# A change to a kernel

A Trainium2 kernel in raw Bass. Each change is traced through the code before it is run; then its result is given, and at the end why.

## The inputs

The reference program's inputs, by name, type and shape:

~~~text
x: float32 [8, 512, 256]
cond_1024: float32 [8, 256]
mask_BxS_bk1: bool [8, 512]
L0_cond_Wq: float32 [256, 256]
L0_cond_bq: float32 [256]
L0_cond_Wk: float32 [256, 256]
L0_cond_bk: float32 [256]
L0_cond_Wv: float32 [256, 256]
L0_cond_bv: float32 [256]
L0_cond_Wo: float32 [256, 256]
L0_cond_bo: float32 [256]
L0_cond_Wln1: float32 [256, 512]
L0_cond_bln1: float32 [512]
L0_cond_Wln2: float32 [256, 512]
L0_cond_bln2: float32 [512]
L0_cond_W1: float32 [256, 1024]
L0_cond_b1: float32 [1024]
L0_cond_W2: float32 [1024, 256]
L0_cond_b2: float32 [256]
L1_cond_W_mod: float32 [256, 1536]
L1_cond_b_mod: float32 [1536]
L1_cond_W_qkv: float32 [256, 3072]
L1_cond_W_out: float32 [1024, 256]
L1_cond_b_out: float32 [256]
L1_cond_W1: float32 [256, 1024]
L1_cond_b1: float32 [1024]
L1_cond_W2: float32 [1024, 256]
L1_cond_b2: float32 [256]
L2_cond_qkv_w: float32 [768, 256]
L2_cond_qkv_b: float32 [768]
L2_cond_proj_w: float32 [256, 256]
L2_cond_proj_b: float32 [256]
L2_cond_fc1_w: float32 [1024, 256]
L2_cond_fc1_b: float32 [1024]
L2_cond_fc2_w: float32 [256, 1024]
L2_cond_fc2_b: float32 [256]
L2_cond_ada_w: float32 [1536, 256]
L2_cond_ada_b: float32 [1536]
L3_cond_norm1_w: float32 [256]
L3_cond_norm1_b: float32 [256]
L3_cond_norm2_w: float32 [256]
L3_cond_norm2_b: float32 [256]
L3_cond_adaln1_W: float32 [256, 768]
L3_cond_adaln1_b: float32 [768]
L3_cond_adaln2_W: float32 [256, 768]
L3_cond_adaln2_b: float32 [768]
L3_cond_in_proj_W: float32 [256, 1024]
L3_cond_conv_w: float32 [512, 1, 4]
L3_cond_conv_b: float32 [512]
L3_cond_x_proj_W: float32 [512, 80]
L3_cond_dt_proj_W: float32 [16, 512]
L3_cond_dt_proj_b: float32 [512]
L3_cond_A_log: float32 [512, 32]
L3_cond_Dp: float32 [512]
L3_cond_out_proj_W: float32 [512, 256]
L3_cond_w1: float32 [256, 384]
L3_cond_w2: float32 [256, 384]
L3_cond_w3: float32 [384, 256]
~~~

## The kernel

This version passes the check below. Parts that the changes do not touch are left out, as marked.

~~~python
import concourse.bass as bass
from concourse import mybir
import math
from contextlib import ExitStack
from dataclasses import dataclass
FP32 = mybir.dt.float32
FP32R = mybir.dt.float32r
BF16 = mybir.dt.bfloat16
U8 = mybir.dt.uint8
ALU = mybir.AluOpType
ACT = mybir.ActivationFunctionType
AX = mybir.AxisListType
P = 128
B, T, D = 8, 512, 256
TT = T // P
DC = D // P
H = 16
GH = 4
NG = H // GH
# ... lines 20 to 22 left out
Q_PART = (0, 0, 1, 1, 0, 2)
K_PART = (0, 1, 0, 1, 2, 0)
# ... lines 25 to 29 left out
IC = DI // P
NS = 32
DTR = D // 16
NJ = 2
HB = P // NJ
DTL = NS
TAPS = 4
HID = (int(2 / 3 * 2 * D) + 63) // 64 * 64
HC = HID // P
# ... lines 39 to 45 left out
        self.of = dict(zip(names, pool))
        self.each, self.batch = dict(each), 0
    def __getitem__(self, name):
        return self.of[name]
    def at(self, name, n):
        return self.of[name], self.batch * self.each.get(name, 0) + n
# ... lines 52 to 57 left out
        self.end = [end for _, end, _ in regions]
# ... lines 59 to 122 left out
        self.S, self.ident, self.half, self.eps = S, ident, half, eps
# ... lines 124 to 127 left out
        self.xn = sb("ln_xn", [P, TT, D], FP32)
# ... lines 129 to 131 left out
    def stats(self, nc, dve, x, n):
        S = self.S
        for t in range(TT):
            nc.vector.bn_stats(self.st[:, n, t, :], x[:, t, :]).then_inc(S["stats"], 1)
        dve.wait_ge(*S.at("stats", TT * (n + 1)))
        for t in range(TT):
            nc.vector.bn_aggr(self.mv[:, n, t, :], self.st[:, n, t, :]).then_inc(S["aggr"], 1)
    def scaled(self, nc, dve, x, n):
        S = self.S
        dve.wait_ge(*S.at("rstd", n + 1))
        if n or S.batch:
            dve.wait_ge(*S.at("hT_filled", DC * n))
        for t in range(TT):
            nc.vector.tensor_scalar(self.xn[:, t, :], x[:, t, :], self.mv[:, n, t, 0:1], self.rs[:, n, t:t + 1],
                                    ALU.subtract, ALU.mult).then_inc(S["xn"], 1)
    def gpsimd(self, nc, pool, n):
        S = self.S
        pool.wait_ge(*S.at("aggr", TT * (n + 1)))
        nc.gpsimd.tensor_scalar(self.ve[:, n, :], self.mv[:, n, :, 1], self.eps, None, ALU.add)\
            .then_inc(S["var_eps"], 1)
        pool.wait_ge(*S.at("var_eps", n + 1))
        nc.gpsimd.tensor_tensor(self.rs[:, n, :], self.ve[:, n, :], self.half[:, :], ALU.pow).then_inc(S["rstd"], 1)
    def tensor(self, nc, pe, n, banks):
        S = self.S
        pe.wait_ge(*S.at("xn", TT * (n + 1)))
        for c in range(DC):
            for t in range(TT):
                last = nc.tensor.transpose(banks[c][:, t * P:(t + 1) * P], self.xn[:, t, c * P:(c + 1) * P],
                                           self.ident[:, :])
            last.then_inc(S["hT_filled"], 1)
    def scalar(self, nc, act, n, banks, hT, cur, scale, shift):
        S = self.S
# ... lines 164 to 169 left out
        self.norm, self.x, self.mod, self.hT = norm, consts["x"], consts["mod"], hT
        self.mod0, self.n_mod, self.scale, self.shift = mod0, n_mod, scale, shift
        self.cur = sb("cur_ahead", [P, n_mod], FP32)
# ... lines 173 to 177 left out
    def scaled(self, nc, dve, b, n):
        self.norm.scaled(nc, dve, self.of(b), n)
# ... lines 180 to 182 left out
    def stats(self, nc, dve, b, n):
        self.take_columns(nc, dve, b)
        self.norm.stats(nc, dve, self.of(b), n)
# ... lines 186 to 191 left out
            def _(pool):
                self.norm.gpsimd(nc, pool, 0)
            @block.vector
            def _(dve):
                self.vector(nc, dve, 0, 0)
            @block.scalar
            def _(act):
                self.scalar(nc, act, 0, banks)
            @block.tensor
            def _(pe):
                self.norm.tensor(nc, pe, 0, banks)
        nc.all_engine_barrier(sems_to_clear=self.norm.S.range)
class Gates:
    def __init__(self, sb, S, cur, ident, ones, bank, columns, rows=None, diag=None):
        self.S, self.cur, self.ident, self.ones, self.bank, self.columns = S, cur, ident, ones, bank, columns
        self.diag = sb("gate_diag", [P, len(columns), D], FP32) if diag is None else diag
        self.rows = sb("gate_rows", [P, len(columns), D], FP32) if rows is None else rows
# ... lines 209 to 214 left out
    def tensor(self, nc, pe):
        pe.wait_ge(*self.S.at("gate_diag", DC * len(self.columns)))
        for k in range(len(self.columns)):
            last = nc.tensor.matmul(self.bank[:, k * D:(k + 1) * D], self.ones[:, :], self.diag[:, k, :],
                                    start=True, stop=True)
        last.then_inc(self.S["gate_filled"], 1)
# ... lines 221 to 231 left out
        rows = [(row, op) for row, op in ((bias, ALU.add), (gate, ALU.mult)) if row is not None]
# ... lines 233 to 237 left out
        nc.vector.tensor_tensor(x, x, tmp[:, k, :, :], ALU.add).then_inc(S["res"], 1)
    dve.wait_ge(*S.at("res", 2 * steps * (n + 1)))
AHEAD_AT = 5
def mlp_tensor(nc, pe, S, banks, hT, w1, w2, g, norm, ahead=None):
# ... lines 242 to 268 left out
class Modulation:
    FIRST, REST = range(0, MOD1), range(MOD1, MODS)
    def __init__(self, nc, consts, io, sb, banks):
        self.nc, self.io, self.c = nc, io, consts
        self.mod, self.ident, self.ones = consts["mod"], consts["ident"], consts["ones"]
# ... lines 274 to 326 left out
        part = (self.FIRST, self.REST)[n]
# ... lines 328 to 341 left out
        nc, mod = self.nc, self.mod
        part = slice((self.FIRST, self.REST)[n].start, (self.FIRST, self.REST)[n].stop)
# ... lines 344 to 354 left out
        nc, mod = self.nc, self.mod
# ... lines 356 to 374 left out
    ident, ones, mod = consts["ident"], consts["ones"], consts["mod"]
    x = consts["x"]
    gated = masked
# ... lines 378 to 383 left out
    n_mod = 6 * DC if gated else 4 * DC
# ... lines 385 to 395 left out
    RES_STEPS = 3 if gated else 2
# ... lines 397 to 411 left out
        cur = sb("cur", [P, n_mod], FP32)
# ... lines 413 to 425 left out
        tmp = sb("res_tmp", [P, 2, 2, D], FP32)
# ... lines 427 to 429 left out
        bank = [psum[:, n, :] for n in range(8)]
# ... lines 431 to 438 left out
        S = Semaphores(pool_of, LN_SEMS + [
            "load", "ones", "ones_in", "zeroed", "sel", "late", "cur", "gate_diag", "gate_filled", "gate_rows", "qk_filled", "v_filled", "qk", "part1", "rest", "part2",
            "part3", "v", "parts_out0", "parts_out1", "parts_out2", "parts_out3", "stacks0", "stacks1", "valid_in",
            "mask_in", "max_filled", "max_taken", "maxT_filled", "max_part1", "max_part2", "max_rows", "st_filled",
            "exp", "av", "oT", "sum_filled", "rec", "rec_rep", "head_filled", "oT_norm", "y_filled", "res", "up_filled", "gelu",
            "down_filled", "mlp_out", "mlp_res"], {
# ... lines 445 to 453 left out
        norm = Norm(sb, S, ident, consts["half"], eps)
        hT, hT_mlp = sb("hT", [P, DC, T], FP32), sb("hT_mlp", [P, DC, T], FP32)
        ahead = NormAhead(norm, consts, sb, hT, mod0, n_mod, scale1, shift1)
        gates = Gates(sb, S, cur, ident, ones, bank[0], [gate1, gate2]) if gated else None
# ... lines 458 to 674 left out
                def _(sp):
                    setup.load_first(sp)
                    load(sp)
                    setup.load_rest(sp)
                    setup.masks_out(sp)
                    first_sync(sp)
                @block.gpsimd
                def _(pool):
                    setup.constants(pool)
                    norm.gpsimd(nc, pool, 0)
                    first_gpsimd(pool)
                    second_gpsimd(pool)
# ... lines 687 to 702 left out
                def _(act):
                    setup.silu(act)
                    ahead.scalar(nc, act, 0, bank[0:DC])
                    first_scalar_heads(act)
                    first_scalar_norm(act)
                    first_scalar_gelu(act)
                    second_scalar(act)
# ... lines 710 to 729 left out
        def about(b):
            return b + 1 < B, b + 2 < B, x[:, b, :, :]
# ... lines 732 to 793 left out
                    nc.vector.tensor_copy(cur[:, :], mod[:, b, mod0:mod0 + n_mod]).then_inc(S["cur"], 1)
# ... lines 795 to 1079 left out
                    def _(sp):
                        for b in part:
                            S.batch = b - part.start
                            sync_batch(sp, b, F)
                    @block.gpsimd
                    def _(pool):
                        for b in part:
                            S.batch = b - part.start
                            gpsimd_batch(pool, b, F)
                    @block.vector
                    def _(dve):
                        for b in part:
                            S.batch = b - part.start
                            vector_batch(dve, b, F)
                    @block.scalar
                    def _(act):
                        for b in part:
                            S.batch = b - part.start
                            scalar_batch(act, b, F)
                    @block.tensor
                    def _(pe):
                        for b in part:
                            S.batch = b - part.start
                            tensor_batch(pe, b, F)
# ... lines 1104 to 1106 left out
def wide_attention_layer(nc, consts, io, tag, mod0, eps, pool_of, regions):
    ident, ones, mod, x = consts["ident"], consts["ones"], consts["mod"], consts["x"]
    shift1, scale1, gate1, shift2, scale2, gate2 = (k * DC for k in range(6))
    n_mod = 6 * DC
    PAIRS = H // 2
    UNITS = PAIRS * TT
# ... lines 1113 to 1123 left out
    RES_STEPS = 3
    if True:
# ... lines 1126 to 1132 left out
        cur = sb("cur", [P, n_mod], FP32)
# ... lines 1134 to 1140 left out
        tmp = sb("res_tmp", [P, 2, 2, D], FP32)
        psum = consts["psum"]
        bank = [psum[:, n, :] for n in range(8)]
        S = Semaphores(pool_of, LN_SEMS + [
            "load", "late", "cur", "gate_diag", "gate_filled", "gate_rows", "proj_filled", "proj", "st_filled", "neg_max", "exp", "rec",
            "normed", "tr_filled0", "tr_filled1", "probs_T0", "probs_T1", "av", "oT", "y_filled", "res", "up_filled",
            "gelu", "down_filled"], {
            "cur_ahead": 1, "stats": 2 * TT, "aggr": 2 * TT, "var_eps": 2, "rstd": 2, "xn": 2 * TT, "hT_filled": 2 * DC,
            "hT": 2 * DC, "cur": 1, "gate_diag": 2 * DC, "gate_filled": 1, "gate_rows": 1, "proj_filled": PROJ, "proj": PROJ,
# ... lines 1150 to 1152 left out
        norm = Norm(sb, S, ident, consts["half"], eps)
        hT, hT_mlp = sb("hT", [P, DC, T], FP32), sb("hT_mlp", [P, DC, T], FP32)
        ahead = NormAhead(norm, consts, sb, hT, mod0, n_mod, scale1, shift1)
        gates = Gates(sb, S, cur, ident, ones, bank[7], [gate1, gate2], diag=tmp[:, 0, :, :])
        head = lambda j: slice(HD1 * j, HD1 * (j + 1))
        QK, TR, PV, PROJ_BANK = 0, 4, 6, 7
# ... lines 1159 to 1162 left out
        def late_sync(sp):
            for to, of in ((wo, "wo"), (w1, "w1"), (w2, "w2")):
                sp.dma_start(to[:, :, :], io[tag + of].rearrange("(c p) n -> p c n", p=P)).then_inc(S["late"], 16)
            for to, of in ((bo, "bo"), (b2, "b2")):
                sp.dma_start(to[:, :], io[tag + of].unsqueeze(0).broadcast_to([P, D])).then_inc(S["late"], 16)
            sp.dma_start(b1[:, :], io[tag + "b1"]).then_inc(S["late"], 16)
# ... lines 1169 to 1182 left out
        def projected(pair, which, of):
# ... lines 1184 to 1188 left out
            else:
                half = slice(pair % 2 * 2, pair % 2 * 2 + 2)
# ... lines 1191 to 1198 left out
        def take_max(u):
            both = psum[:, QK + 2 * (u % 2):QK + 2 * (u % 2) + 2, :]
# ... lines 1201 to 1244 left out
        first = First(
            S=S, load=load, sync=nothing, rstd=lambda pool: norm.gpsimd(nc, pool, 0),
            stats=lambda dve: ahead.stats(nc, dve, 0, 0), scaled=lambda dve: ahead.scaled(nc, dve, 0, 0),
            xn=norm.xn, hT=hT, cur=ahead.cur, scale=scale1, shift=shift1, gpsimd=first_gpsimd,
# ... lines 1249 to 1252 left out
        def about(b):
            more = b + 1 < B
            return more, 1 if more else 0, x[:, b, :, :]
        def sync_batch(sp, b, F):
            more, n_mlp, x_b = about(b)
            if b == 0:
                late_sync(sp)
            if F:
                sp.wait_ge(*S.at("proj", IN_LOOP))
                F.load(sp)
                sp.wait_ge(*S.at("oT", PAIRS))
                F.sync(sp)
        def gpsimd_batch(pool, b, F):
            more, n_mlp, x_b = about(b)
# ... lines 1267 to 1283 left out
        def vector_batch(dve, b, F):
            more, n_mlp, x_b = about(b)
# ... lines 1286 to 1332 left out
        def scalar_batch(act, b, F):
            more, n_mlp, x_b = about(b)
# ... lines 1335 to 1390 left out
        def tensor_batch(pe, b, F):
            more, n_mlp, x_b = about(b)
# ... lines 1393 to 1525 left out
        def body(following):
            for part in (range(JOINED), range(JOINED, B)):
                F = following if part.stop == B else None
                with nc.Block() as block:
                    @block.sync
                    def _(sp):
                        for b in part:
                            S.batch = b - part.start
                            sync_batch(sp, b, F)
                    @block.gpsimd
                    def _(pool):
                        for b in part:
                            S.batch = b - part.start
                            gpsimd_batch(pool, b, F)
                    @block.vector
                    def _(dve):
                        for b in part:
                            S.batch = b - part.start
                            vector_batch(dve, b, F)
                    @block.scalar
                    def _(act):
                        for b in part:
                            S.batch = b - part.start
                            scalar_batch(act, b, F)
                    @block.tensor
                    def _(pe):
                        for b in part:
                            S.batch = b - part.start
                            tensor_batch(pe, b, F)
                S.batch = 0
                nc.all_engine_barrier(sems_to_clear=consts["all_sems"] if F else S.range)
        return first, body
def mamba_layer(nc, consts, io, tag, mod0, eps, store, pool_of, regions):
    ident, ones, mod, x = consts["ident"], consts["ones"], consts["mod"], consts["x"]
    shift1, scale1, gate1, shift2, scale2, gate2 = (k * DC for k in range(6))
    n_mod = 6 * DC
    PAD = TAPS - 1
    GROUPS = NS // NJ
    UNITS = 2 * GROUPS * IC
# ... lines 1565 to 1570 stand in the diff
    SKEW = 2
    ROWS = DTL + 2 * NS
    dt_rows = (slice(0, DTL), slice(2 * NS, 2 * NS + DTL))
# ... lines 1574 to 1576 left out
    half = lambda k: slice(HB * k, HB * (k + 1))
    def split(i):
        w, g, c = i // (GROUPS * IC), i // IC % GROUPS, i % IC
        return w, g, c
    if True:
# ... lines 1582 to 1590 left out
        a_neg = sb("a_neg", [P, GROUPS, IC, 2], FP32)
        gather = sb("gather", [P, HB], FP32)
        cur = sb("cur", [P, n_mod], FP32)
        sz = sb("silu_z", [P, IC, T], FP32)
        y = sb("y", [P, IC, T], FP32)
        gate_rows = sb("gate_rows", [P, 2, D], FP32)
        dtx_T = sb("dtx_T", [P, 2, TT, DI], FP32)
        b_T = sb("b_T", [P, 2, TT, NS], FP32)
        dt_rep = sb("dt_rep", [P, 2, IC, 2, T], FP32)
        S = Semaphores(pool_of, LN_SEMS + [
# ... lines 1601 to 1607 stand in the diff
        psum = consts["psum"]
        bank = [psum[:, n, :] for n in range(8)]
        bx_psum = lambda i: psum[:, 2 * (i % 2):2 * (i % 2) + 2, :]
        y_psum = psum[:, 4:8, :]
        IN_BANKS = (2, 3, 0, 1)
# ... lines 1613 to 1616 left out
        c_dram = nc.dram_tensor(f"{tag}_c_dram", (2, NS, T), FP32, kind="Internal").ap()
        norm = Norm(sb, S, ident, consts["half"], eps)
        hT = sb("hT", [P, DC, T], FP32)
        ahead = NormAhead(norm, consts, sb, hT, mod0, n_mod, scale1, shift1)
        dc = sb("dt_and_c", [ROWS, 2, T], FP32)
        gates = Gates(sb, S, cur, ident, ones, bank[6], [gate1, gate2], gate_rows)
        hT_mlp = sb("hT_mlp", [P, DC, T], FP32)
        tmp = sb("res_tmp", [P, 2, 2, D], FP32)
        hid = sb("hid", [P, HC, T], FP32)
        xp = sb("x_padded", [P, IC, T + 2 * PAD], FP32)
        xs = sb("xs", [P, IC, 2, T], FP32)
        dt_all = sb("dt", [P, IC, 2, T], FP32)
        dtx_B = sb("dtx_B", [P, 2, TT, IC * 2, NJ, HB], FP32)
        decay = sb("decay", [P, DECAYS, 2, T], FP32)
        c_rep = sb("c_rep", [P, CS, T], FP32)
# ... lines 1632 to 1637 stand in the diff
        def load(sp):
            sp.dma_start(win[:, :, :], io[tag + "win"].rearrange("(c p) n -> p c n", p=P)).then_inc(S["load"], 16)
            sp.dma_start(cw[:, :, :], io[tag + "conv_w"].rearrange("(c p) k -> p c k", p=P)).then_inc(S["load"], 16)
# ... lines 1641 to 1649 left out
        def late_sync(sp):
            for to, of in ((wout, "wout"), (w1, "w1"), (w2, "w2"), (w3, "w3")):
                sp.dma_start(to[:, :, :], io[tag + of].rearrange("(c p) n -> p c n", p=P)).then_inc(S["late"], 16)
        def gather_columns(dve):
            for k in range(2):
                nc.vector.tensor_copy(gather[half(k), :], ident[half(k), half(k)]).then_inc(S["gather"], 1)
# ... lines 1656 to 1661 left out
        def scale_pair(q):
            k, c = q // IC, q % IC
            w, g, _ = split(k * IC)
            for op in (2 * c, 2 * c + 1)[0:1 if c == IC - 1 else 2]:
                t, j = op // NJ, op % NJ
                nc.scalar.activation(dtx_B[:, (k + 1) % 2, t, :, j, :],
                                     dtx_T[:, w, t, :].rearrange("p (b d) -> p b d", d=HB), ACT.Copy,
                                     scale=b_T[:, w, t, NJ * g + j:NJ * g + j + 1]).then_inc(S["dtxB"], 1)
        def scale_last(k):
            w, g, _ = split(k * IC)
            t, j = TT - 1, NJ - 1
            nc.gpsimd.tensor_scalar(dtx_B[:, (k + 1) % 2, t, :, j, :],
                                    dtx_T[:, w, t, :].rearrange("p (b d) -> p b d", d=HB),
                                    b_T[:, w, t, NJ * g + j:NJ * g + j + 1], 1.0,
                                    ALU.mult, ALU.mult).then_inc(S["dtxB_pool"], 1)
        def decay_unit(i):
            w, g, c = split(i)
            for s in range(2):
                nc.scalar.activation(decay[:, i % DECAYS, s, 1:T], dt_rep[:, w, c, s, 1:T], ACT.Exp,
                                     scale=a_neg[:, g, c, s:s + 1]).then_inc(S["decay"], 1)
        def fill_bx(i):
            k, c = i // IC, i % IC
            for s in range(2):
                for t in range(TT):
                    last = nc.tensor.transpose(
                        bx_psum(i)[:, s, t * P:(t + 1) * P],
                        dtx_B[:, (k + 1) % 2, t, 2 * c + s, :, :].rearrange("p j d -> p (j d)"), ident[:, :])
            last.then_inc(S["bx_filled"], 1)
        def between_sync(sp):
# ... lines 1691 to 1699 left out
        def pads(pool):
# ... lines 1701 to 1703 left out
        def between_gpsimd(pool, end, begin):
# ... lines 1705 to 1728 left out
        def between_vector(dve, x_end, nxt, combine_last):
            end, begin = x_end is not None, nxt < B
# ... lines 1731 to 1737 left out
            def y_init(c):
                dve.wait_ge(*S.at("y_first", c + 1))
                dve.wait_ge(*S.at("xs", 2 * (c + 1)))
                nc.vector.scalar_tensor_tensor(y[:, c, :], xs[:, c, 1, ::-1], dp[:, c:c + 1], y[:, c, :],
                                               ALU.mult, ALU.add).then_inc(S["y_init"], 1)
            if end:
                dve.wait_ge(*S.at("gate_rows", 1))
# ... lines 1745 to 1750 left out
            if end:
                norm.scaled(nc, dve, x_end, 1 if begin else 0)
            if begin:
                for c in range(IC // 2, IC):
                    y_init(c)
                for c in range(IC):
                    dve.wait_ge(*S.at("dt", c + 1))
                    dve.wait_ge(*S.at("y_init", c + 1))
                    nc.vector.tensor_tensor(xs[:, c, :, :], dt_all[:, c, :, :], xs[:, c, :, :],
                                            ALU.mult).then_inc(S["dtx"], 1)
            if end:
                for j in range(HC):
# ... lines 1763 to 1769 stand in the diff
                act.wait_ge(*S.at("in_filled", c + 1))
                nc.scalar.activation(xp[:, c, PAD:PAD + T], bank[banks[c]], ACT.Copy).then_inc(S["in_taken"], 1)
                act.wait_ge(*S.at("in_taken", c + 1))
                for w in range(2):
                    src = xp[:, c, 0:T] if w == 0 else xp[:, c, T + 2 * PAD - 1:2 * PAD - 1:-1]
                    nc.scalar.activation(xs[:, c, w, :], src, ACT.Identity, bias=cb[:, c:c + 1],
                                         scale=cw[:, c, 0:1]).then_inc(S["tap0"], 1)
        def between_scalar(act, end, begin, nxt):
            if begin and end:
                ahead.scalar(nc, act, 0, bank[0:DC])
                act.wait_ge(*S.at("cur", 1))
                act.wait_ge(*S.at("hc", UNITS))
                take_x(act, IN_BANKS)
            elif end:
                act.wait_ge(*S.at("cur", 1))
                act.wait_ge(*S.at("hc", UNITS))
                gates.scalar(nc, act)
            def silu_z(c):
                act.wait_ge(*S.at("in_filled", IC + c + 1))
                nc.scalar.activation(sz[:, c, :], bank[IN_BANKS[c]], ACT.Silu).then_inc(S["in_taken"], 1)
            def silu_x(c):
                for w in range(2):
                    act.wait_ge(*S.at("taps", 2 * ((TAPS - 1) * c + TAPS - 2) + w + 1))
                    nc.scalar.activation(xs[:, c, w, :], xs[:, c, w, :], ACT.Silu).then_inc(S["xs"], 1)
            def y_first(c):
# ... lines 1795 to 1858 left out
        def project_in(pe, m, banks=IN_BANKS):
            if m >= IC:
                pe.wait_ge(*S.at("in_taken", m - IC + 1))
            for c in range(DC):
                last = nc.tensor.matmul(bank[banks[m % IC]], win[:, c, m * P:(m + 1) * P], hT[:, c, :],
                                        start=(c == 0), stop=(c == DC - 1))
            last.then_inc(S["in_filled"], 1)
        def between_tensor(pe, end, begin):
# ... lines 1867 to 1876 left out
            def project_x(c):
# ... lines 1878 to 1880 left out
                for w in range(2):
                    last = nc.tensor.matmul(bank[DC_BANKS[w]][0:ROWS, :], xpw[:, c, x_cols[w]], xs[:, c, w, :],
                                            start=(c == 0), stop=(c == IC - 1))
                    if c == IC - 1:
                        last.then_inc(S["dc_filled"], 1)
            def project_dt(c):
                if c == 0:
                    pe.wait_ge(*S.at("dc", 2))
                    pe.wait_ge(*S.at("in_taken", 2 * IC - 2))
                if c == 1:
                    pe.wait_ge(*S.at("in_taken", 2 * IC))
                if c == 2 and end:
                    pe.wait_ge(*S.at("res", 2 * 2))
                if c == 3:
                    pe.wait_ge(*S.at("dt", 1))
                for w in range(2):
                    last = nc.tensor.matmul(dt_banks(c)[:, w, :], dtw[dt_rows[w], c * P:(c + 1) * P],
                                            dc[dt_rows[w], w, :], start=True, stop=True)
                last.then_inc(S["dt_filled"], 1)
            def fill_dtx_T(c):
                pe.wait_ge(*S.at("dtx", c + 1))
                if c == 0:
                    pe.wait_ge(*S.at("dt", 2))
                for w in range(2):
                    if c:
                        pe.wait_ge(*S.at("dtxT", 2 * (c - 1) + w + 1))
                    for t in range(TT):
# ... lines 1908 to 1913 stand in the diff
                if j == 2 and begin:
                    pe.wait_ge(*S.at("dt", 4))
# ... lines 1916 to 1919 left out
                last.then_inc(S["up_filled"], 1)
            if begin:
                project_in(pe, IC)
                project_in(pe, IC + 1)
# ... lines 1924 to 1933 left out
                last.then_inc(S["bT_filled"], 1)
                project_dt(2)
                project_dt(3)
            if end:
                if begin:
                    pe.wait_ge(*S.at("bT", 1))
                norm.tensor(nc, pe, 1 if begin else 0, bank[6:8])
            if begin:
                fill_dtx_T(0)
            if end:
                pe.wait_ge(*S.at("hT", (2 if begin else 1) * DC))
                project_up(0)
            if begin:
                for c in range(1, IC):
                    fill_dtx_T(c)
# ... lines 1949 to 1955 stand in the diff
                                                hid[:, j, t * P:(t + 1) * P], w3[:, j, :],
# ... lines 1957 to 1971 stand in the diff
            sp.dma_start(dp[:, :], io[tag + "dp"]).then_inc(S["load_a"], 16)
            sp.dma_start(a_neg[:, :, :, :].rearrange("p g c s -> p (g c s)"), io[tag + "alog"]).then_inc(S["load_a"], 16)
            between_sync(sp)
        def first_tensor_project(pe):
            pe.wait_ge(*S.at("load", 16 * LOADS))
            pe.wait_ge(*S.at("hT", DC))
            for m in range(IC):
                project_in(pe, m, FIRST_BANKS)
        def first_vector_end(dve):
            gather_columns(dve)
            between_vector(dve, None, 0, None)
        def first_scalar_end(act):
            act.wait_ge(*S.at("load_a", 48))
            between_scalar(act, False, True, 0)
        first = First(
            S=S, load=load, sync=first_sync, rstd=lambda pool: norm.gpsimd(nc, pool, 0),
            stats=lambda dve: ahead.stats(nc, dve, 0, 0), scaled=lambda dve: ahead.scaled(nc, dve, 0, 0),
            xn=norm.xn, hT=hT, cur=ahead.cur, scale=scale1, shift=shift1,
            gpsimd_begin=zero_gpsimd, gpsimd_heads=pads, gpsimd=lambda pool: between_gpsimd(pool, False, True),
# ... lines 1991 to 2136 stand in the diff
    "condT": lambda a: a["cond_1024"].T,
    "mask": lambda a: a["mask_BxS_bk1"],
    "mod_w": lambda a: _join(1, a["L0_cond_Wln1"], a["L0_cond_Wln2"], a["L1_cond_W_mod"], a["L2_cond_ada_w"].T,
# ... lines 2140 to 2219 left out
def program(nc, io, out):
    for name, dt, rows in (("valid", FP32, B), ("valid16", BF16, B), ("bar16", BF16, B), ("ones16", BF16, 1)):
        io[name] = nc.dram_tensor(f"{name}_dram", (rows, T), dt, kind="Internal").ap()
    with ExitStack() as ctx:
# ... lines 2224 to 2226 left out
                  "half": sb("minus_half", [P, TT], FP32)}
        pools = [[ctx.enter_context(nc.semaphore(f"body{k}_{n}")) for n in range(BODY_SEMS)] for k in range(2)]
        consts["all_sems"] = range(pools[0][0].num, pools[1][-1].num + 1)
        consts["psum"] = ctx.enter_context(nc.psum_tensor("psum", [P, 8, T], FP32))
# ... lines 2231 to 2234 left out
        def store(sp, b):
            sp.dma_start(out[b].rearrange("(t p) d -> p t d", p=P), consts["x"][:, b, :, :]).then_inc(s_out, 16)
# ... lines 2237 to 2243 left out
        with nc.Block() as block:
            @block.sync
            def _(sp):
                store(sp, B - 1)
                sp.wait_ge(s_out, 16 * B)
# ... lines 2249 to 2263 left out
~~~

## The check

Each version is built for the chip and then run in the instruction-level simulator with its race detector on. The run must end, and the outputs must be finite and agree with the reference within bounds. A version can fail by a data race, a semaphore race, a deadlock, NaN or inf, wrong values, a read of memory that it has not written, or a refusal by the build. The simulator fills memory that was never written with NaN and refuses most reads of bytes that still belong to an earlier tile. The race detector takes semaphore waits and drains, with what follows from them, as order. Queue order serves between TensorE's matmuls and transposes, except in the row-tile case below; on another engine it does not order a compute instruction's write after an earlier compute instruction's read, whatever the distance. It also counts as data races, when nothing orders them, two engines on one PSUM bank and 32-partition quadrant, reads included; two matmuls from different row tiles of one tiling mode into one bank and quadrant; and two Pool instructions in which different Q7 cores both read or both write the same 16 partitions, the cores being counted from each operand's start partition. A wait on an engine's compute instruction covers its earlier compute instructions. Most reads of SBUF or PSUM bytes last written under another tensor's name are refused, padding included.

## Change 1, to the kernel above

~~~diff
--- before.py
+++ after.py
@@ -1565,6 +1565,8 @@
     OPS = TT * NJ
     DECAYS, HS, HCS, CS = 3, 3, 4, 4
     PAIRS_AHEAD = 6
+    RES_STEPS = 2
+    RESIDUAL_AFTER, STORE_AT = 1, 3
     FILLED = 2
     DECAYED = DECAYS - 1
     STATS_AFTER, SCALED_AFTER = UNITS - 5, UNITS - 3
@@ -1601,7 +1603,15 @@
             "zeroed", "load", "load_a", "a_neg", "gather", "late", "cur", "gate_diag", "gate_filled", "gate_rows", "pads", "in_filled", "in_taken", "tap0", "taps", "xs",
             "dc_filled", "dc", "bT_filled", "bT", "c_out", "dt_filled", "dt", "y_first", "y_init", "dtx",
             "dtxT_filled", "dtxT", "zero", "c_rep", "dtxB", "dtxB_pool", "decay", "bx_filled", "scan",
-            "hc", "y_sum", "combine", "gated", "y_filled", "res", "up_filled", "silu", "prod", "down_filled"])
+            "hc", "y_sum", "combine", "gated", "y_filled", "res", "up_filled", "silu", "prod", "down_filled"], {
+            "cur_ahead": 1, "stats": 2 * TT, "aggr": 2 * TT, "var_eps": 2, "rstd": 2, "xn": 2 * TT, "hT_filled": 2 * DC,
+            "hT": 2 * DC, "cur": 1, "gate_diag": 2 * DC, "gate_filled": 1, "gate_rows": 1, "pads": 2, "in_filled": 2 * IC,
+            "in_taken": 2 * IC, "tap0": 2 * IC, "taps": 2 * (TAPS - 1) * IC, "xs": 2 * IC, "dc_filled": 2, "dc": 2,
+            "bT_filled": 1, "bT": 1, "c_out": 32, "dt_filled": IC, "dt": IC, "y_first": IC, "y_init": IC, "dtx": IC,
+            "dtxT_filled": 2 * IC, "dtxT": 2 * IC, "zero": 1, "c_rep": 16 * NJ * UNITS // IC,
+            "dtxB": (OPS - 1) * UNITS // IC, "dtxB_pool": UNITS // IC, "decay": 2 * UNITS, "bx_filled": UNITS,
+            "scan": UNITS, "hc": UNITS, "y_sum": UNITS, "combine": 2 * IC, "gated": IC, "y_filled": 2,
+            "res": 2 * 2 * RES_STEPS, "up_filled": HC, "silu": HC, "prod": HC, "down_filled": 2})
         s_dt_rep = [nc.alloc_semaphore(f"{tag}_dt_rep{c}") for c in range(IC)]
         PER_CHUNK = 16 * 2 * NJ
         dt_rep_of = lambda b: PER_CHUNK * (b + 1)
@@ -1632,6 +1642,7 @@
         h_buf = sb("h", [P, HS * 2 * T + SKEW], FP32)
         h = h_buf[:, SKEW:].rearrange("p (r s t) -> p r s t", r=HS, s=2)
         hc = sb("hc", [P, HCS, 2, T], FP32)
+        mlp_tmp = hc[:, HCS - 1, :, :].rearrange("p s (t n) -> p s t n", n=D)
         def zero_gpsimd(pool):
             nc.gpsimd.memset(xpw[:, :, :], 0.0).then_inc(S["zeroed"], 1)
             nc.gpsimd.memset(dtw[:, :], 0.0).then_inc(S["zeroed"], 1)
@@ -1763,7 +1774,8 @@
                     dve.wait_ge(*S.at("silu", j + 1))
                     nc.vector.tensor_tensor(hid[:, j, :], hid[:, j, :], bank[UP_BANKS[j][1]],
                                             ALU.mult).then_inc(S["prod"], 1)
-                residual(nc, dve, S, bank[6:8], None, gates.rows[:, 1, :], tmp, x_end, 1, "down_filled")
+                if not begin:
+                    mlp_residual(dve, x_end)
         def take_x(act, banks):
             act.wait_ge(*S.at("pads", 2))
             for c in range(IC):
@@ -1908,6 +1920,12 @@
                         last = nc.tensor.transpose(bank[w][:, t * P:(t + 1) * P], xs[:, c, w, t * P:(t + 1) * P],
                                                    ident[:, :])
                     last.then_inc(S["dtxT_filled"], 1)
+            def first_fill(i):
+                groups = UNITS // IC if end else 1
+                pe.wait_ge(*S.at("dtxB", (OPS - 1) * groups))
+                pe.wait_ge(*S.at("dtxB_pool", groups))
+                pe.wait_ge(*S.at("dtxT", 2 * IC))
+                fill_bx(i)
             def project_up(j):
                 if j == 0 and begin:
                     pe.wait_ge(*S.at("dt", 3))
@@ -1949,7 +1967,11 @@
             if end:
                 for j in range(1, HC):
                     project_up(j)
+                if begin:
+                    first_fill(0)
                 pe.wait_ge(*S.at("prod", HC))
+                if begin:
+                    first_fill(1)
                 for t in range(TT):
                     for j in range(HC):
                         last = nc.tensor.matmul(bank[6 + t // 2][:, (t % 2) * D:(t % 2 + 1) * D],
@@ -1957,15 +1979,10 @@
                                                 start=(j == 0), stop=(j == HC - 1))
                     if t % 2:
                         last.then_inc(S["down_filled"], 1)
-            if begin:
-                groups = UNITS // IC if end else 1
-                pe.wait_ge(*S.at("dtxB", (OPS - 1) * groups))
-                pe.wait_ge(*S.at("dtxB_pool", groups))
-                pe.wait_ge(*S.at("dtxT", 2 * IC))
-                if not end:
-                    pe.wait_ge(*S.at("dt", IC))
+            if begin and not end:
+                pe.wait_ge(*S.at("dt", IC))
                 for i in range(FILLED):
-                    fill_bx(i)
+                    first_fill(i)
         FIRST_BANKS = (7, 6, 0, 1)
         def first_sync(sp):
             sp.dma_start(dtb[:, :], io[tag + "dtb"]).then_inc(S["load_a"], 16)
@@ -1991,146 +2008,190 @@
             tensor_project=first_tensor_project, tensor_end=lambda pe: between_tensor(pe, False, True),
             vector_down=convolve, vector_end=first_vector_end,
             scalar_heads=lambda act: take_x(act, FIRST_BANKS), scalar_end=first_scalar_end)
+        def about(b):
+            return b + 1 < B, x[:, b, :, :]
+        def mlp_residual(dve, x_b):
+            residual(nc, dve, S, bank[6:8], None, gates.rows[:, 1, :], mlp_tmp, x_b, 1, "down_filled")
+        def sync_batch(sp, b):
+            begin, x_of_b = about(b)
+            if S.batch:
+                sp.wait_ge(*S.at("dtxT_filled", 0))
+            for k in range(UNITS // IC):
+                if k == STORE_AT and b:
+                    sp.wait_ge(*S.at("res", 0))
+                    store(sp, b - 1)
+                w, g, _ = split(k * IC)
+                if k == 2 and b == 0:
+                    late_sync(sp)
+                if k >= CS:
+                    sp.wait_ge(*S.at("hc", IC * (k - CS + 1)))
+                for j in range(NJ):
+                    sp.dma_start(c_rep[half(j), k % CS, :],
+                                 c_dram[w, NJ * g + j, :].unsqueeze(0).broadcast_to([HB, T]))\
+                        .then_inc(S["c_rep"], 16)
+                sp.wait_ge(*S.at("c_rep", 16 * NJ * (k + 1)))
+            if begin:
+                between_sync(sp)
+        def gpsimd_batch(pool, b):
+            begin, x_of_b = about(b)
+            for i in range(UNITS):
+                k = i // IC + 1
+                if i % IC == 0 and k < UNITS // IC:
+                    if k >= 2:
+                        pool.wait_ge(*S.at("bx_filled", IC * (k - 1) - FILLED))
+                    elif S.batch:
+                        pool.wait_ge(*S.at("down_filled", 0))
+                    scale_last(k)
+                if i % IC == 0:
+                    pool.wait_ge(*S.at("c_rep", 16 * NJ * (i // IC + 1)))
+                if i == 0:
+                    for c in range(IC):
+                        pool.wait_ge(s_dt_rep[c], dt_rep_of(b))
+                if i == HCS - 1 and S.batch:
+                    pool.wait_ge(*S.at("res", 0))
+                if i >= HCS:
+                    pool.wait_ge(*S.at("y_sum", i - HCS + 1))
+                pool.wait_ge(*S.at("scan", i + 1))
+                c_of_i = c_rep[:, i // IC % CS, :].unsqueeze(1).broadcast_to([P, 2, T])
+                nc.gpsimd.tensor_tensor(hc[:, i % HCS, :, :], h[:, i % HS, :, :], c_of_i,
+                                        ALU.mult).then_inc(S["hc"], 1)
+                if i == STATS_AFTER and begin:
+                    norm.gpsimd(nc, pool, 0)
+            between_gpsimd(pool, True, begin)
+        def vector_batch(dve, b):
+            begin, x_of_b = about(b)
+            def scan_unit(i):
+                if i == 0 and S.batch:
+                    dve.wait_ge(*S.at("zero", 0))
+                if i >= FILLED or S.batch:
+                    dve.wait_ge(*S.at("bx_filled", i + 1 - FILLED))
+                if i >= DECAYED or S.batch:
+                    dve.wait_ge(*S.at("decay", 2 * (i + 1 - DECAYED)))
+                if i >= HS:
+                    dve.wait_ge(*S.at("hc", i - HS + 1))
+                both = lambda part: part.rearrange("p s t -> p (s t)")
+                nc.vector.tensor_tensor_scan(both(h[:, i % HS, :, :]), both(decay[:, i % DECAYS, :, :]),
+                                             both(bx_psum(i)), 0.0, ALU.mult, ALU.add).then_inc(S["scan"], 1)
+            def combine_first(c):
+                dve.wait_ge(*S.at("y_sum", (GROUPS - 1) * IC + c + 1))
+                nc.vector.tensor_tensor(y[:, c, :], y_psum[:, c, :], y[:, c, :],
+                                        ALU.add).then_inc(S["combine"], 1)
+            def combine_last(c):
+                dve.wait_ge(*S.at("y_sum", UNITS - IC + c + 1))
+                nc.vector.tensor_tensor(y[:, c, :], y_psum[:, c, ::-1], y[:, c, :],
+                                        ALU.add).then_inc(S["combine"], 1)
+                dve.wait_ge(*S.at("combine", IC + c + 1))
+                nc.vector.tensor_tensor(sz[:, c, :], y[:, c, :], sz[:, c, :], ALU.mult).then_inc(S["gated"], 1)
+            for i in range(UNITS):
+                scan_unit(i)
+                w, g, c = split(i)
+                if i == RESIDUAL_AFTER and S.batch:
+                    S.batch -= 1
+                    mlp_residual(dve, x[:, b - 1, :, :])
+                    S.batch += 1
+                if i == RESIDUAL_AFTER:
+                    nc.vector.tensor_copy(cur[:, :], mod[:, b, mod0:mod0 + n_mod]).then_inc(S["cur"], 1)
+                if w == 1 and g == 0:
+                    combine_first(c)
+                if i == STATS_AFTER and begin:
+                    ahead.stats(nc, dve, b + 1, 0)
+                if i == SCALED_AFTER and begin:
+                    ahead.scaled(nc, dve, b + 1, 0)
+            between_vector(dve, x_of_b, b + 1, combine_last)
+        def scalar_batch(act, b):
+            begin, x_of_b = about(b)
+            def scales(q):
+                k, c = q // IC, q % IC
+                if c == 0 and k >= 2:
+                    act.wait_ge(*S.at("bx_filled", IC * (k - 1) - FILLED))
+                if k == 1 and c == 2 and S.batch:
+                    act.wait_ge(*S.at("down_filled", 0))
+                scale_pair(q)
+            def decays(i):
+                if i >= DECAYS:
+                    act.wait_ge(*S.at("scan", i - DECAYS + 1))
+                if i < IC:
+                    act.wait_ge(s_dt_rep[i], dt_rep_of(b))
+                decay_unit(i)
+            for q in range(IC, PAIRS_AHEAD):
+                scales(q)
+            for i in range(UNITS):
+                if i + DECAYED < UNITS:
+                    decays(i + DECAYED)
+                if i + PAIRS_AHEAD < UNITS:
+                    scales(i + PAIRS_AHEAD)
+            between_scalar(act, True, begin, b + 1)
+        def tensor_batch(pe, b):
+            begin, x_of_b = about(b)
+            def fill(i):
+                k, c = i // IC, i % IC
+                if c == 0 and k:
+                    pe.wait_ge(*S.at("dtxB", (OPS - 1) * k))
+                    pe.wait_ge(*S.at("dtxB_pool", k))
+                if i >= 2:
+                    pe.wait_ge(*S.at("scan", i - 1))
+                fill_bx(i)
+            def y_sum(i):
+                w, g, c = split(i)
+                if w == 1 and g == 0:
+                    pe.wait_ge(*S.at("combine", c + 1))
+                if i >= 2 and w == 0 and g == 0 and S.batch:
+                    pe.wait_ge(*S.at("res", 0))
+                pe.wait_ge(*S.at("hc", i + 1))
+                for s in range(2):
+                    last = nc.tensor.matmul(y_psum[half(s), c, :], gather[:, :], hc[:, i % HCS, s, :],
+                                            start=(g == 0), stop=(g == GROUPS - 1))
+                last.then_inc(S["y_sum"], 1)
+            for i in range(UNITS):
+                if FILLED <= i + 1 < UNITS:
+                    fill(i + 1)
+                if i >= 2:
+                    y_sum(i - 2)
+            if begin:
+                pe.wait_ge(*S.at("scan", UNITS - 1))
+                norm.tensor(nc, pe, 0, bank[0:DC])
+            y_sum(UNITS - 2)
+            if begin:
+                pe.wait_ge(*S.at("scan", UNITS))
+                pe.wait_ge(*S.at("hT", DC))
+                project_in(pe, 0)
+            y_sum(UNITS - 1)
+            if begin:
+                project_in(pe, 1)
+                project_in(pe, 2)
+                project_in(pe, 3)
+            if b == 0:
+                pe.wait_ge(*S.at("late", 16 * 4))
+            between_tensor(pe, True, begin)
         def body():
-            for b in range(B):
-                begin = b + 1 < B
-                x_of_b = x[:, bass.ds(b, 1), :, :].rearrange("p b t d -> p (b t) d")
-                with nc.Block() as block:
-                    @block.sync
-                    def _(sp):
-                        if b:
-                            store(sp, b - 1)
-                        for k in range(UNITS // IC):
-                            w, g, _ = split(k * IC)
-                            if k == 2 and b == 0:
-                                late_sync(sp)
-                            if k >= CS:
-                                sp.wait_ge(*S.at("hc", IC * (k - CS + 1)))
-                            for j in range(NJ):
-                                sp.dma_start(c_rep[half(j), k % CS, :],
-                                             c_dram[w, NJ * g + j, :].unsqueeze(0).broadcast_to([HB, T]))\
-                                    .then_inc(S["c_rep"], 16)
-                            sp.wait_ge(*S.at("c_rep", 16 * NJ * (k + 1)))
-                        if begin:
-                            between_sync(sp)
-                    @block.gpsimd
-                    def _(pool):
-                        for i in range(UNITS):
-                            k = i // IC + 1
-                            if i % IC == 0 and k < UNITS // IC:
-                                if k >= 2:
-                                    pool.wait_ge(*S.at("bx_filled", IC * (k - 1) - FILLED))
-                                scale_last(k)
-                            if i % IC == 0:
-                                pool.wait_ge(*S.at("c_rep", 16 * NJ * (i // IC + 1)))
-                            if i == 0:
-                                for c in range(IC):
-                                    pool.wait_ge(s_dt_rep[c], dt_rep_of(b))
-                            if i >= HCS:
-                                pool.wait_ge(*S.at("y_sum", i - HCS + 1))
-                            pool.wait_ge(*S.at("scan", i + 1))
-                            c_of_i = c_rep[:, i // IC % CS, :].unsqueeze(1).broadcast_to([P, 2, T])
-                            nc.gpsimd.tensor_tensor(hc[:, i % HCS, :, :], h[:, i % HS, :, :], c_of_i,
-                                                    ALU.mult).then_inc(S["hc"], 1)
-                            if i == STATS_AFTER and begin:
-                                norm.gpsimd(nc, pool, 0)
-                        between_gpsimd(pool, True, begin)
-                    @block.vector
-                    def _(dve):
-                        def scan_unit(i):
-                            if i >= FILLED:
-                                dve.wait_ge(*S.at("bx_filled", i + 1 - FILLED))
-                            if i >= DECAYED:
-                                dve.wait_ge(*S.at("decay", 2 * (i + 1 - DECAYED)))
-                            if i >= HS:
-                                dve.wait_ge(*S.at("hc", i - HS + 1))
-                            both = lambda part: part.rearrange("p s t -> p (s t)")
-                            nc.vector.tensor_tensor_scan(both(h[:, i % HS, :, :]), both(decay[:, i % DECAYS, :, :]),
-                                                         both(bx_psum(i)), 0.0, ALU.mult, ALU.add).then_inc(S["scan"], 1)
-                        def combine_first(c):
-                            dve.wait_ge(*S.at("y_sum", (GROUPS - 1) * IC + c + 1))
-                            nc.vector.tensor_tensor(y[:, c, :], y_psum[:, c, :], y[:, c, :],
-                                                    ALU.add).then_inc(S["combine"], 1)
-                        def combine_last(c):
-                            dve.wait_ge(*S.at("y_sum", UNITS - IC + c + 1))
-                            nc.vector.tensor_tensor(y[:, c, :], y_psum[:, c, ::-1], y[:, c, :],
-                                                    ALU.add).then_inc(S["combine"], 1)
-                            dve.wait_ge(*S.at("combine", IC + c + 1))
-                            nc.vector.tensor_tensor(sz[:, c, :], y[:, c, :], sz[:, c, :], ALU.mult).then_inc(S["gated"], 1)
-                        for i in range(UNITS):
-                            scan_unit(i)
-                            w, g, c = split(i)
-                            if i == 0:
-                                nc.vector.tensor_copy(cur[:, :], mod[:, b, mod0:mod0 + n_mod]).then_inc(S["cur"], 1)
-                            if w == 1 and g == 0:
-                                combine_first(c)
-                            if i == STATS_AFTER and begin:
-                                ahead.stats(nc, dve, b + 1, 0)
-                            if i == SCALED_AFTER and begin:
-                                ahead.scaled(nc, dve, b + 1, 0)
-                        between_vector(dve, x_of_b, b + 1, combine_last)
-                    @block.scalar
-                    def _(act):
-                        def scales(q):
-                            k, c = q // IC, q % IC
-                            if c == 0 and k >= 2:
-                                act.wait_ge(*S.at("bx_filled", IC * (k - 1) - FILLED))
-                            scale_pair(q)
-                        def decays(i):
-                            if i >= DECAYS:
-                                act.wait_ge(*S.at("scan", i - DECAYS + 1))
-                            if i < IC:
-                                act.wait_ge(s_dt_rep[i], dt_rep_of(b))
-                            decay_unit(i)
-                        for q in range(IC, PAIRS_AHEAD):
-                            scales(q)
-                        for i in range(UNITS):
-                            if i + DECAYED < UNITS:
-                                decays(i + DECAYED)
-                            if i + PAIRS_AHEAD < UNITS:
-                                scales(i + PAIRS_AHEAD)
-                        between_scalar(act, True, begin, b + 1)
-                    @block.tensor
-                    def _(pe):
-                        def fill(i):
-                            k, c = i // IC, i % IC
-                            if c == 0 and k:
-                                pe.wait_ge(*S.at("dtxB", (OPS - 1) * k))
-                                pe.wait_ge(*S.at("dtxB_pool", k))
-                            if i >= 2:
-                                pe.wait_ge(*S.at("scan", i - 1))
-                            fill_bx(i)
-                        def y_sum(i):
-                            w, g, c = split(i)
-                            if w == 1 and g == 0:
-                                pe.wait_ge(*S.at("combine", c + 1))
-                            pe.wait_ge(*S.at("hc", i + 1))
-                            for s in range(2):
-                                last = nc.tensor.matmul(y_psum[half(s), c, :], gather[:, :], hc[:, i % HCS, s, :],
-                                                        start=(g == 0), stop=(g == GROUPS - 1))
-                            last.then_inc(S["y_sum"], 1)
-                        for i in range(UNITS):
-                            if FILLED <= i + 1 < UNITS:
-                                fill(i + 1)
-                            if i >= 2:
-                                y_sum(i - 2)
-                        if begin:
-                            pe.wait_ge(*S.at("scan", UNITS - 1))
-                            norm.tensor(nc, pe, 0, bank[0:DC])
-                        y_sum(UNITS - 2)
-                        if begin:
-                            pe.wait_ge(*S.at("scan", UNITS))
-                            pe.wait_ge(*S.at("hT", DC))
-                            project_in(pe, 0)
-                        y_sum(UNITS - 1)
-                        if begin:
-                            project_in(pe, 1)
-                            project_in(pe, 2)
-                            project_in(pe, 3)
-                        if b == 0:
-                            pe.wait_ge(*S.at("late", 16 * 4))
-                        between_tensor(pe, True, begin)
-                nc.all_engine_barrier(sems_to_clear=S.range)
+            with nc.Block() as block:
+                @block.sync
+                def _(sp):
+                    for b in range(B):
+                        S.batch = b
+                        sync_batch(sp, b)
+                @block.gpsimd
+                def _(pool):
+                    for b in range(B):
+                        S.batch = b
+                        gpsimd_batch(pool, b)
+                @block.vector
+                def _(dve):
+                    for b in range(B):
+                        S.batch = b
+                        vector_batch(dve, b)
+                @block.scalar
+                def _(act):
+                    for b in range(B):
+                        S.batch = b
+                        scalar_batch(act, b)
+                @block.tensor
+                def _(pe):
+                    for b in range(B):
+                        S.batch = b
+                        tensor_batch(pe, b)
+            S.batch = 0
+            nc.all_engine_barrier(sems_to_clear=S.range)
         return first, body
 _INPUTS = {
     "x": lambda a: a["x"],
~~~

### Trace

1. Hunks in order.
 - RES_STEPS=2, RESIDUAL_AFTER=1 and STORE_AT=3 are new.
 - The semaphore table gains per-batch counts, so `S.at` returns batch·each + n.
 - `mlp_tmp` is a view of `hc` slot 3.
 - `between_vector` runs the MLP residual only when `not begin`.
 - `first_fill(i)` replaces the tail fills. Fill 0 comes before `prod`, fill 1 after it, and both come before the down matmuls.
 - The body becomes five per-engine functions in one Block. Seven inner barriers and clears go, and waits on `zero`, `dtxT_filled`, `down_filled` and `res` come in.

2. Constants. IC is 4, which `psum[:, 4:8]` indexed by c supports, so GROUPS=16 and UNITS=128. OPS=8, and HID=384 gives HC=3. `mlp_tmp` is [P,2,2,256], the shape of `tmp`. `hc` is [P,4,2,512], so slot 3 holds 1024 fp32 and the rearrange is exact.

3. Do the counts per batch match the table?
 - bx_filled: in-loop fills 2..127 give 126, and `first_fill` gives 2, so 128.
 - decay: units 2..127 give 252. The next two units must come from the between part, as the passing code needs them for scans 0 and 1, so 256.
 - dtxB: 7 for each of k=1..31, plus k=0 of the next image, so 224 = 7·32. dtxB_pool is 32.
 - c_rep: 16·2·32 = 1024.
 - combine: 4+4 = 8.
 - res: two residuals of two halves and two steps, so 8.
 - dtxT_filled: two per fill call as printed for the visible loop. `pe.wait_ge(*S.at("dtxT", 2 * (c - 1) + w + 1))` followed by an increment inside `for w` gives 2·4 = 8.
 - in_taken: 4+4. tap0: 8. hT_filled: norm 0 and norm 1, two each, so 4.
 - Part of the producers of `zero`, `pads` and `c_out` is left out. `act.wait_ge(*S.at("pads", 2))` agrees with 2.
 Batch 7 may fall short of a full round, but no batch follows it.

4. Batch borders on Vector, b=1. Scan 0 waits bx_filled at 128−1=127, which is `first_fill(0)`, then decay at 256−2=254, which is unit 0, and zero at 1. Scan 1 waits 128 and 256. For b=0 these are skipped, and the barrier after the first part covers them. `h` slots 0 and 1 were last read by Pool units 126 and 127. `combine_last(3)` waited y_sum 128, and TensorE had waited hc 128 before that, so the reuse is ordered.

5. Does the deferred residual address the right batch? `S.batch -= 1` makes down_filled and res refer to image b−1, and x is `x[:, b - 1, :, :]`. Its res increments are numbers 5..8 of that batch. The next residual gives 8b+1..8b+4, and `project_dt` waits 8b+4. The batch value is restored before `cur` is copied. Batch 7 runs its own residual inside `between_vector`, after down_filled.

6. Scratch in `hc` slot 3. The last reader is y_sum(127), issued on TensorE before the down matmuls, and the residual waits down_filled, which covers the earlier TensorE read. The next writer is Pool unit 3, behind `if i == HCS - 1 and S.batch: pool.wait_ge(*S.at("res", 0))`, value 8b. That orders Pool after the Vector reads and writes. Slots 0..2 are written after scan 1..3 of the new batch, which Vector issues after its y_sum 128 wait.

7. PSUM banks 6 and 7. Vector reads them in the deferred residual while TensorE is in the new batch. y_sum(0) and y_sum(1) use banks 4 and 5. y_sum(2) opens bank 6 behind `i >= 2 and w == 0 and g == 0 and S.batch` on res 8b. The same condition covers unit 3 and bank 7. The gate matmul into bank 6 is far later.

8. Could `first_fill(0)` hit banks 0 and 1 while an up projection is still read there? UP_BANKS is left out. The printed order is `fill_dtx_T(0)`, up 0, `fill_dtx_T(1..3)`, up 1, up 2. The fills use banks 0 and 1 after up 0 and wait only dtx and dtxT, so up 0 is not there. `project_up(0)` waits dt 3 and `project_up(2)` waits dt 4, the drains of other dt banks. No printed up wait covers the last dtxT, as banks 0 and 1 would need for ups 1 and 2. Nothing printed puts up there. `first_fill` itself waits dtxT 8. `first_fill(1)` writes banks 2 and 3 only after prod 3.

9. `cur` is overwritten at i=1. Its readers in image b−1 are the ACT norm for the MLP and the gates. The residual's down_filled wait follows up projections that waited hT, and gate rows were already used, so all reads are ordered. `gate_rows` is rewritten by ACT after its hc UNITS wait. That depends on scan 128, issued after the residual read the rows.

10. Sync. c_rep slots 0..3 were last read by Pool in groups 28..31. `sp.wait_ge(*S.at("dtxT_filled", 0))` is a TensorE increment issued after y_sum(127), which waited hc 128. The `c_dram` read needs c_out complete, and that wait is in left-out lines. The old clear at the barrier had to be ordered after its increments, which a wait by some engine gives. `store` at k=3 waits res 8b, so x of image b−1 is final, and its completion is waited at the end.

11. dtx_B. k=1 writes slot 0, last read by units 124..127 of the old batch, before y_sum(127). ACT has waited hc 128, and Pool issued those products. k=2 waits bx_filled 128b+2, meaning fills 2 and 3 finished reading slot 1. The down_filled waits on ops 4..6 and on Pool's op guard the t=2,3 part. The large tensors (x, dt_rep, dtx_B, dtx_T, xs, dt_all, hc, h, decay, xp, sz, y, c_rep) sum to about 216 KiB, more than the usable 208, so some bytes must be shared. dtx_B laid from the start of hT_mlp would put t=2 on `hid`, whose last reader is the down matmul, and t=1 on `tmp`, which is no longer used late. That agrees with the waits, but the allocator lines are left out. Sharing of c_rep or h with dt_all, a DMA source, cannot be settled. The old code carried s_dt_rep across its barrier and had the same waits there.

12. Decay. Unit 2 uses slot 2, last scanned as unit 125, before hc 128. Unit 3 waits scan 128b+1. Both wait `s_dt_rep`.

13. Deadlock across the border. TensorE goes from down to fill(2), which waits scan 128b+1. Scan 0 needs fill 0, already issued. Vector then needs down_filled, also issued. Pool's unit 0 waits down_filled, c_rep and s_dt_rep. ACT's `scales(6)` waits down_filled. TensorE y_sum(2) and Pool unit 3 wait res, which Vector gives right after scan 1. Scan 3 needs hc 1, given by Pool unit 0. No cycle appears.

14. Semaphore races. Each count has one producing engine, or is a DMA series waited to its full multiple per group, so a batch running ahead does not let a different increment meet a wait. The only clear follows the full barrier.

15. Weighing. No fault is found in the printed lines. The riskiest new access is the Vector residual reading banks 6 and 7 and writing `hc` slot 3 inside the next batch. It is closed by the res waits in `y_sum` and at Pool unit 3. What remains is overlaid memory in left-out lines, where a data race would be the likely form. The forecast is a pass.

Verdict before the run: it passes the check (chance of passing: 76 in 100).

### Result

The version failed with a data race.

~~~text
RaceCondition: Single-core race (core 0)
WRITE(l3__hc_189) without proper synchronization with prior op READ(l3__dt_184) that updates l3__dt_rep3 to 96, but this WRITE only waited on l3__dt_rep3 >= 64. The prior op is SDMA packets on HWDGE queue of SP (qSPDynamicHW) engines 0,1,2,3,4,5,6,7,8,9,10,11,12,13,14,15 (#770 on engine 0).
Prior Instruction I-27583 :  SP DMACopy out=[dt.float32@l3__dt_rep_169_set+527360:[[8192, 64], [4096, 2], [1, 512]]] in=[dt.float32@l3__dt_184_set+3072:[[4096, 64], [512, 2], [1, 512]]] queue=qSPDynamicHW mode=Copy oob_is_err=True cce_op=AluOpType.bypass single_packet=False ant_dge_precooked=False  update:S[l3__dt_rep3]+=16
Current Instruction I-33252 : DVE TensorTensor wait:S[body1_52]>=1 out=[dt.float32@l3__hc_189_set+3072:[[4096, 128], [1, 512]]] in=[dt.float32@psum_set+3072:[[4096, 128], [1, 512]], dt.float32@l3__gate_rows_166_set+256:[[512, 128], [0, 2], [1, 256]]] op=AluOpType.mult  update:S[body1_48]++1
~~~

## Trying a fix

The Vector write at hc+3072 is `hc` slot 3 (3·1024), the scratch `mlp_tmp`. The earlier read, by an SP DMA, starts at dt+3072, chunk 3 of `dt_all`, so the two tensors share bytes. That DMA brings l3__dt_rep3 to 96. `PER_CHUNK` is 64, so it belongs to image 1, complete at `dt_rep_of(1)` = 128; the write was ordered only after 64, image 0. The deferred residual follows scan 1, whose decay waits reach chunks 0 and 1 only. Pool waits for all four chunks before writing `hc`; the change's residual writes it without them. The repair must supply those waits on Vector, before the scratch write. All four mirror Pool's guard, since the exact overlay is in left-out lines. The last image's residual already follows scans behind those counts.

~~~diff
--- before.py
+++ after.py
@@ -2087,4 +2087,6 @@
                 w, g, c = split(i)
                 if i == RESIDUAL_AFTER and S.batch:
+                    for chunk in range(IC):
+                        dve.wait_ge(s_dt_rep[chunk], dt_rep_of(b))
                     S.batch -= 1
                     mlp_residual(dve, x[:, b - 1, :, :])
~~~

Vector then writes `mlp_tmp` only after every dt copy of image b has landed, hence has read `dt_all`. The counts are those Pool waits for. The copies do not need the deferred residual: the store and the res waits that do come later, so no cycle appears. The next image's increments follow scans issued after these waits. The remaining risk is another overlay in left-out lines, or a fault in the border waits that this race hid; a pass is likelier. Chance of passing: 77 in 100.

The patched version passed the check.

The pass confirms that Vector's missing wait was the fault; the patched version was not run on a chip. It adds more order than the message asks for: the message names chunk 3, and a wait on `s_dt_rep[IC - 1]` alone would cover it. Whether the other three waits guard bytes of slot 3 rests on the overlay in left-out lines. "whose decay waits reach chunks 0 and 1 only" guesses at left-out lines: those decays are issued there.

## Why change 1 failed

The message shows the full count not waited for, and the Trainium skill's DMA page gives the rule: a wait for the full completion count orders later work behind a DMA, and a smaller count does not tell which bytes have landed. A wait on another engine helps Vector only if something Vector waits for comes after it. ACT's `decays(3)` and Pool's loop wait for the chunk in question, but neither stands before anything that Vector waits for ahead of the multiply.

In the passing kernel the residual wrote `tmp`, and the printed writer of `hc`, Pool, first waited `pool.wait_ge(s_dt_rep[c], dt_rep_of(b))`.

On a chip the overwrite could reach bytes not yet copied and corrupt `dt_rep`. How often is not run.

The trace in hindsight. Step 6 went wrong. It said of slot 3 that "The last reader is y_sum(127)", assuming only accesses under the name `hc` touch those bytes. Step 11 computed 216 KiB, concluded that some bytes must be shared and named `dt_all` as a DMA source. It then closed with "The old code carried s_dt_rep across its barrier and had the same waits there". That spoke only of `c_rep` and `h` sharing with `dt_all`, and left out `hc`. It does not carry over to the new access: no Vector wait on `s_dt_rep` is printed in the failing version. Step 15 repeated step 6's error when it called the write to `hc` slot 3 closed by the `res` waits: those order the next writers after the residual, not the residual after the DMA.

The printed clue is Pool's loop over all four `s_dt_rep[c]` at i=0. Pool's product reads `h` and `c_rep` and writes `hc`, never `dt_rep`, so the wait most likely guards shared bytes, with `hc` the prime suspect. Step 13 listed this wait only as a deadlock edge. Asking whether the new Vector writer of `hc` has the same guard would have shown that no printed wait before it covers chunk 3.

To carry over. When scratch moves into a buffer that another engine used to write, list every wait that engine makes before its first write, above all waits its operands do not explain, and check that the new writer is ordered behind each of them that guards the buffer's bytes.
